# A change to a kernel

A Trainium2 kernel in raw Bass. Each change is traced through the code before it is run; then its result is given, and at the end why.

## The inputs

From the reference program:

~~~python
kernel_name = 'mk_macaron_d4_jaxref_r8_cdd0c4'
~~~

The reference program's inputs, by name, type and shape:

~~~text
L0_attn_x: float32 [16, 256, 128]
L0_attn_wq: float32 [128, 128]
L0_attn_bq: float32 [128]
L0_attn_wk: float32 [128, 128]
L0_attn_bk: float32 [128]
L0_attn_wv: float32 [128, 128]
L0_attn_bv: float32 [128]
L0_attn_wo: float32 [128, 128]
L0_attn_bo: float32 [128]
L0_ffn_router_w: float32 [128, 8]
L0_ffn_router_b: float32 [8]
L0_ffn_w1: float32 [8, 128, 1024]
L0_ffn_b1: float32 [8, 1024]
L0_ffn_w2: float32 [8, 512, 128]
L0_ffn_b2: float32 [8, 128]
L1_attn_Wq: float32 [128, 128]
L1_attn_Wk: float32 [128, 128]
L1_attn_Wv: float32 [128, 128]
L1_attn_Wo: float32 [128, 128]
L1_attn_bo: float32 [128]
L1_ffn_router_w: float32 [64, 128]
L1_ffn_w_gate: float32 [64, 128, 96]
L1_ffn_w_up: float32 [64, 128, 96]
L1_ffn_w_down: float32 [64, 96, 128]
L1_ffn_ws_gate_up: float32 [128, 192]
L1_ffn_ws_down: float32 [96, 128]
L2_attn_W_Q: float32 [128, 1024]
L2_attn_W_K: float32 [128, 1024]
L2_attn_W_V: float32 [128, 1024]
L2_attn_W_fc: float32 [1024, 128]
L2_attn_gamma: float32 [128]
L2_attn_beta: float32 [128]
L2_ffn_Wr: float32 [48, 128]
L2_ffn_W1: float32 [48, 4, 128, 128]
L2_ffn_b1: float32 [48, 4, 128]
L2_ffn_W2: float32 [48, 4, 128, 32]
L2_ffn_b2: float32 [48, 4, 32]
L3_attn_W_q: float32 [128, 128]
L3_attn_W_k: float32 [128, 128]
L3_attn_W_v: float32 [128, 128]
L3_attn_W_o: float32 [128, 128]
L3_ffn_w1_w: float32 [512, 128]
L3_ffn_w1_s: float32 [512]
L3_ffn_w2_w: float32 [512, 128]
L3_ffn_w2_s: float32 [512]
L3_ffn_h1_w: float32 [512, 512]
L3_ffn_h1_s: float32 [512]
L3_ffn_h2_w: float32 [512, 512]
L3_ffn_h2_s: float32 [512]
L3_ffn_w3_w: float32 [128, 512]
L3_ffn_w3_s: float32 [128]
~~~

## The kernel

This version passes the check below. Parts that the changes do not touch are left out, as marked.

~~~python
from contextlib import ExitStack, contextmanager
import concourse.bass as bass
from concourse import mybir
F32 = mybir.dt.float32
BF16 = mybir.dt.bfloat16
U32 = mybir.dt.uint32
ALU = mybir.AluOpType
ACT = mybir.ActivationFunctionType
AX = mybir.AxisListType
P = 128
D = 128
B, N = 16, 256
TOKENS = B * N
TILES = TOKENS // P
CT = 4
CW = CT * P
CHUNKS = TILES // CT
class Signal:
    def __init__(self, sem, ahead):
        self.sem = sem
        self.ahead = ahead
    def past(self, n):
        return n + 1 + self.ahead
class Stage:
# ... lines 25 to 32 left out
    def sig(self, name, ahead=0):
        s = Signal(self.ctx.enter_context(self.nc.semaphore(self.prefix + name)), ahead)
        self.made.append(s)
        return s
# ... lines 37 to 39 left out
    def reset_pool_dmas(self, pool):
        nums = [s.sem.num for s in self.pools]
        pool.dma_reset(range(min(nums), max(nums) + 1))
    def sb(self, name, shape, dt=F32):
        return self.ctx.enter_context(self.nc.sbuf_tensor(self.prefix + name, shape, dt))
    def ps(self, name, shape, dt=F32):
        return self.ctx.enter_context(self.nc.psum_tensor(self.prefix + name, shape, dt))
    def ready(self):
        nums = [s.sem.num for s in self.made]
        self.nc.sync.sem_clear(range(min(nums), max(nums) + 1))
        if self.pools:
            nums = [s.sem.num for s in self.pools]
# ... lines 52 to 62 left out
class Core:
    def __init__(self, nc, ctx, inputs, out):
# ... lines 65 to 67 left out
        def sb(name, shape, dt=F32):
            return ctx.enter_context(nc.sbuf_tensor(name, shape, dt))
# ... lines 70 to 75 left out
        self.ident = sb("ident", [P, P])
# ... lines 77 to 80 left out
        self.xnt = sb("xnt", [P, 2, CW])
        self.all_xn = sb("all_xn", [P, TILES, D])
        self.rows_dram = nc.dram_tensor("rows_dram", (TOKENS, D), F32, kind="Internal").ap()
        self.table_dram = nc.dram_tensor("table_dram", (TOKENS + 64, D + 68), F32, kind="Internal").ap()
        self.acc_dram = nc.dram_tensor("acc_dram", (4 * (TOKENS + 64), D), F32, kind="Internal").ap()
# ... lines 86 to 91 stand in the diff
    s.tp_banks = tp_banks
    s.xn_ready = s.sig("xn_ready")
    s.tp_ready = s.sig("tp_ready", 2)
    s.xnt_ready = s.sig("xnt_ready", 2)
    s.scale_ready = s.sig("scale_ready")
    s.var_ready = s.sig("var_ready")
    s.tp = s.ps("tp", [P, tp_banks, CW])
def ln_scales_dve(dve, core, s, ln_eps=1e-5):
# ... lines 100 to 115 left out
def ln_scales_pool(pool, core, s, chunks=range(CHUNKS)):
# ... lines 117 to 120 left out
def ln_dve(dve, core, s, c, u, copied=None):
# ... lines 122 to 127 left out
        last = dve.tensor_scalar(core.xn[:, u, j, :], core.x[:, bass.ds(t, 1), :],
                                 core.mean[:, bass.ds(t, 1)], core.rstd[:, bass.ds(t, 1)],
                                 ALU.subtract, ALU.mult)
    last.then_inc(s.xn_ready.sem, 1)
def ln_pe(pe, core, s, c, u):
    pe.wait_ge(s.xn_ready.sem, s.xn_ready.past(c))
    pe.wait_ge(s.xnt_ready.sem, s.xnt_ready.past(c - s.tp_banks))
    for j in range(CT):
        last = pe.transpose(s.tp[:, u % s.tp_banks, j * P:(j + 1) * P], core.xn[:, u, j, :], core.ident[:, :])
    last.then_inc(s.tp_ready.sem, 1)
def ln_act(act, core, s, c, u):
    act.wait_ge(s.tp_ready.sem, s.tp_ready.past(c))
    act.activation(core.xnt[:, u, :], s.tp[:, u % s.tp_banks, :], ACT.Copy).then_inc(s.xnt_ready.sem, 1)
def new_sums_dve(dve, core, c, tiles=range(CT)):
    for j in tiles:
        t = c * CT + j
        last = dve.bn_stats(core.sums[:, bass.ds(t, 1), :], core.x[:, bass.ds(t, 1), :])
    return last
def each_pair(eng, first, last, body):
    assert first % 2 == 0 and last % 2 == 0
    with eng.Fori(first // 2, last // 2) as pair:
# ... lines 149 to 156 left out
HEADS = 16
# ... lines 158 to 174 left out
        self.earlier = s.sb("earlier", [P, P])
# ... lines 176 to 179 left out
        self.after = s.sb("after", [P, TILES], BF16)
# ... lines 181 to 183 left out
def l0_ffn(core, held, load):
# ... lines 185 to 190 left out
    with stage(nc) as s:
# ... lines 192 to 271 left out
        y_done = s.sig("y_done")
# ... lines 273 to 348 left out
        def _(dve):
# ... lines 350 to 377 left out
            for c in range(CHUNKS):
# ... lines 379 to 385 left out
                dve.tensor_tensor(rows(logits, c * CT, CT), yp[:, 0:CT * EXPERTS].rearrange("p (t e) -> p t e", e=EXPERTS),
                                  rb[:, :].unsqueeze(1).to_broadcast([P, CT, EXPERTS]), ALU.add).then_inc(logits_kept.sem, 1)
# ... lines 388 to 444 left out
            dve.tensor_tensor(slot_id[:, :, 1, :], slot_hot[:, :, :],
                              held.after[:, :].unsqueeze(2).to_broadcast([P, TILES, SLOTS]), ALU.mult).then_inc(tile_ids.sem, 1)
# ... lines 447 to 478 left out
            def add(i):
                dve.wait_ge(y_done.sem, y_done.past(i))
                xi = xg[:, bass.ds(i, 1), 0:D]
                dve.tensor_tensor(xi, yp[:, 0:P].unsqueeze(1), xi, ALU.add).then_inc(y_taken.sem, 1)
# ... lines 483 to 500 left out
        def _(act):
            for c in range(CHUNKS):
                ln_act(act, core, s, c, c % 2)
            def fill_xs(i, u, half, more):
                act.wait_ge(gathered[u].sem, half * 16 + 16 * (more + 1))
# ... lines 506 to 509 left out
            def keep_xst(i, u):
                act.wait_ge(xt_done.sem, xt_done.past(i))
                act.activation(xst[:, u, :], xt, ACT.Copy).then_inc(xst_kept.sem, 1)
# ... lines 513 to 516 left out
            act.activation(slot_id[:, :, 0, :], slot_hot[:, :, :], ACT.Copy, scale=held.part[:, 0:1]).then_inc(part_ids.sem, 1)
# ... lines 518 to 523 left out
            def body(i, u, before, after, half):
# ... lines 525 to 531 left out
                act.activation(ht[:, u, :, :], htp[:, u, :, :], ACT.Copy, scale=0.5).then_inc(ht_kept.sem, 1)
# ... lines 533 to 542 left out
        def _(pe):
# ... lines 544 to 546 left out
            for c in range(CHUNKS):
                if c + 1 < CHUNKS:
                    ln_pe(pe, core, s, c + 1, 1 - c % 2)
                pe.wait_ge(s.xnt_ready.sem, s.xnt_ready.past(c))
# ... lines 551 to 574 left out
            def turn(i, u):
                pe.wait_ge(xs_ready.sem, xs_ready.past(i))
                pe.wait_ge(xst_kept.sem, xst_kept.past(i - 1))
                pe.transpose(xt, xs[:, u, 0:D], core.ident[:, :]).then_inc(xt_done.sem, 1)
# ... lines 579 to 610 left out
def l0_attn(core):
    nc, w = core.nc, core.w
    NT = N // P
# ... lines 614 to 617 left out
    with stage(nc) as s:
# ... lines 619 to 637 left out
        ot = s.sb("ot", [P, NT, P])
# ... lines 639 to 646 left out
        filled = s.sig("filled")
# ... lines 648 to 651 left out
        xnt_ready = s.sig("xnt_ready")
# ... lines 653 to 659 left out
        o_ready = s.sig("o_ready")
        o_turned = s.sig("o_turned")
        ot_kept = s.sig("ot_kept")
        y_done = s.sig("y_done")
        x_added = s.sig("x_added")
# ... lines 665 to 755 left out
            def add(b):
                xs = rows(core.x, b * NT, NT)
                dve.wait_ge(y_done.sem, y_done.past(b))
                dve.tensor_tensor(xs, xs, back[:, 1, :, :], ALU.add).then_inc(x_added.sem, 1)
                dve.drain()
                for t in range(NT):
                    dve.bn_stats(core.sums[:, bass.ds(b * NT + t, 1), :], core.x[:, bass.ds(b * NT + t, 1), :])
# ... lines 763 to 823 left out
        def _(pe):
# ... lines 825 to 851 left out
            def out_product(b):
                pe.wait_ge(ot_kept.sem, ot_kept.past(b))
                for t in range(NT):
                    pe.matmul(back[:, 1, t, :], ot[:, t, :], wo[:, :], start=True, stop=False)
                    last = pe.matmul(back[:, 1, t, :], ones_b[:, :], bias3[:, 3 * P:4 * P], start=False, stop=True)
                last.then_inc(y_done.sem, 1)
# ... lines 858 to 884 left out
def l1_ffn(core):
    nc, w = core.nc, core.w
    EXPERTS, _, F = w["L1_ffn_w_gate"].shape
    CAP = 64
    PAIRS = EXPERTS // 2
    TOP = 8
    RING = 4
    HALF = TILES // 2
    ROUNDS = CAP // TOP
    GROUP = 4
# ... lines 895 to 899 left out
    with stage(nc) as s:
# ... lines 901 to 937 left out
        both = s.sb("both", [EXPERTS, 2 * CAP])
# ... lines 939 to 955 left out
        tp = s.ps("tp", [P, 2, CW])
# ... lines 957 to 969 left out
        xnt_ready = s.sig("xnt_ready")
# ... lines 971 to 998 left out
        y_done = s.sig("y_done")
# ... lines 1000 to 1097 left out
        def _(dve):
# ... lines 1099 to 1195 left out
            pairs = lambda t: t[:, :].rearrange("p (n u) -> p u n", u=2)
# ... lines 1197 to 1237 left out
        def _(act):
# ... lines 1239 to 1250 left out
            def exp(c):
                act.wait_ge(shifted.sem, shifted.past(c))
                here = table_rows[:, c * CT:(c + 1) * CT, D:D + EXPERTS]
# ... lines 1254 to 1388 left out
def l1_attn(core):
# ... lines 1390 to 1392 left out
    with stage(nc) as s:
# ... lines 1394 to 1398 left out
        kn = s.sb("kn", [P, CT, P])
        qt = s.sb("qt", [P, CT, P])
# ... lines 1401 to 1421 left out
        y_done = s.sig("y_done")
        x_added = s.sig("x_added", 1)
# ... lines 1424 to 1434 left out
        def _(dve):
# ... lines 1436 to 1443 left out
            def invert(c, u):
                dve.wait_ge(exp_done.sem, exp_done.past(2 * c + 1))
                dve.reciprocal(ksum[:, u, :], ksum[:, u, :])
                dve.reciprocal(qsum[:, u, :], qsum[:, u, :])
                dve.drain()
                dve.tensor_scalar(ksum[:, u, :], ksum[:, u, :], CTX_SCALE, None, ALU.mult)
# ... lines 1450 to 1512 left out
        def _(pe):
# ... lines 1514 to 1533 left out
            def body(c, u, ahead=2):
# ... lines 1535 to 1562 left out
                last.then_inc(y_done.sem, 1)
# ... lines 1564 to 1568 left out
def l2_ffn(core, held=None):
    nc, w = core.nc, core.w
    EXPERTS, S, _, _ = w["L2_ffn_W1"].shape
    K = D // S
    CAP = int(1.5 * TOKENS / EXPERTS)
# ... lines 1574 to 1576 left out
    LANES = 32
# ... lines 1578 to 1585 left out
    with stage(nc) as s:
# ... lines 1587 to 1608 left out
        before = s.sb("before", [P, CAP // 2])
# ... lines 1610 to 1636 left out
        tp = s.ps("tp", [P, 2, CW])
# ... lines 1638 to 1644 left out
        filled = s.sig("filled")
# ... lines 1646 to 1651 left out
        xnt_ready = s.sig("xnt_ready")
# ... lines 1653 to 1671 left out
        y_done = s.sig("y_done")
# ... lines 1673 to 1684 left out
        def _(sp):
# ... lines 1686 to 1692 left out
            sp.wait_ge(filled.sem, 1)
# ... lines 1694 to 1711 left out
            def move(g):
                sp.wait_ge(best_found.sem, best_found.past(g))
                sp.dma_start(other[0:LANES, :, :], lists[LANES:2 * LANES, :, :]).then_inc(moved.sem, 16)
                sp.dma_start(other[2 * LANES:3 * LANES, :, :], lists[3 * LANES:P, :, :]).then_inc(moved.sem, 16)
            def move2(g):
                sp.wait_ge(sorted_ready.sem, sorted_ready.past(g))
                sp.dma_start(other2[:, :, :], merge[2 * LANES:3 * LANES, 1, :, :]).then_inc(moved2.sem, 16)
            move(0)
            move2(0)
            for n in range(EXPERTS - RING):
                sp.wait_ge(y_done.sem, y_done.past(n))
# ... lines 1723 to 1734 left out
        def _(pool):
            ln_scales_pool(pool, core, s, range(2))
            pool.memset(zero[:, :, :], 0.0).then_inc(filled.sem, 1)
# ... lines 1738 to 1744 left out
            def gather(n):
                if n in (0, LANES):
                    pool.wait_ge(index_ready.sem, index_ready.past(n // LANES))
# ... lines 1748 to 1768 left out
        def _(dve):
# ... lines 1770 to 1815 left out
            def sort_step(j):
                n = 3 * LANES
                far = CAP // 2 >> j
                def half(buf, field, side):
# ... lines 1820 to 1861 left out
            def place(g):
                dve.wait_ge(slots_turned.sem, slots_turned.past(g))
                first, count = GROUPS[g]
                here = slice(first, first + count)
# ... lines 1866 to 1902 left out
            for q in range(4):
                dve.wait_ge(acc_loaded[q].sem, 32)
                c8 = slice(q * 8, (q + 1) * 8)
# ... lines 1906 to 1910 left out
        def _(act):
            act.wait_ge(wr_turned.sem, 1)
            act.activation(wr[:, 0:EXPERTS], lp[:, 0, 0:EXPERTS], ACT.Copy)
            act.activation(wr[:, EXPERTS:2 * LANES], lp[:, 0, 0:2 * LANES - EXPERTS], ACT.Copy)
            act.activation(b1[:, :, :], lp[:, 1, 0:S * EXPERTS].rearrange("p (j e) -> p j e", e=EXPERTS), ACT.Copy).then_inc(wr_kept.sem, 1)
            def keep_logits(i):
                act.wait_ge(routed.sem, routed.past((i // 2 + 1) * CHUNKS - 2 + i % 2))
                act.activation(lt[:, i // 2, i % 2, :], lp[:, i, :], ACT.Copy).then_inc(logits_kept.sem, 1)
            for c in range(CHUNKS):
                act.wait_ge(tp_ready.sem, tp_ready.past(c))
                act.activation(xnt[:, c, :], tp[:, c % 2, :], ACT.Copy).then_inc(xnt_ready.sem, 1)
            for i in range(4):
                keep_logits(i)
            if held:
                for (m, ob, _, _), loaded in zip(held.mats, raw_loaded):
                    act.wait_ge(loaded.sem, 32)
                    for o in range(ob):
                        last = act.activation(raw[m][:, o, :], raw[m][:, o, :], ACT.Copy, scale=scl[m][:, o:o + 1])
                    last.then_inc(raw_scaled.sem, 1)
                n = 0
                for m, ob, width, half in held.mats:
                    for o in range(ob if width > P else 1):
                        act.wait_ge(raw_turned.sem, raw_turned.past(n))
                        to = held.wt[m][:, 0, :].rearrange("p (q i) -> p q i", q=4) if width == P else held.wt[m][:, :, o * P:(o + 1) * P]
                        act.activation(to, hu[:, n % 2, :].rearrange("p (q i) -> p q i", q=4), ACT.Copy, scale=half).then_inc(wt_kept.sem, 1)
# ... lines 1936 to 1939 left out
            def turn(n):
# ... lines 1941 to 1943 left out
                act.activation(xgt[:, n % 2, :], tp[:, 0, 0:P], ACT.Copy).then_inc(xt_kept.sem, 1)
            def gelu(n):
                u = n % 2
                act.wait_ge(h_done.sem, h_done.past(n))
                if n >= 2:
                    act.wait_ge(y_done.sem, y_done.past(n - 2))
# ... lines 1950 to 1952 left out
            def keep(n):
                u = n % 2
                if n in (0, LANES):
                    act.wait_ge(index_ready.sem, index_ready.past(n // LANES))
                act.wait_ge(y_done.sem, y_done.past(n))
                if n >= RING:
                    act.wait_ge(added[u].sem, 16 * ((n - RING) // 2 + 1))
                act.activation(yo[:, n % RING, :].rearrange("p (j c) -> p j c", j=S),
                               lp[:, u, :].rearrange("p (j c) -> p j c", j=S)[:, :, 0:K], ACT.Copy,
# ... lines 1962 to 1974 left out
        def _(pe):
            pe.wait_ge(w_loaded.sem, 32)
            pe.transpose(lp[:, 0, 0:EXPERTS], wr_raw[:, :], core.ident[0:EXPERTS, 0:EXPERTS])
            for j in range(S):
                last = pe.transpose(lp[:, 1, j * EXPERTS:(j + 1) * EXPERTS], b1_raw[:, j * P:(j + 1) * P], core.ident[0:EXPERTS, 0:EXPERTS])
            last.then_inc(wr_turned.sem, 1)
            def turn_x(c):
                pe.wait_ge(xn_ready.sem, xn_ready.past(c))
                if c >= 2:
                    pe.wait_ge(xnt_ready.sem, xnt_ready.past(c - 2))
                for j in range(CT):
                    last = pe.transpose(tp[:, c % 2, j * P:(j + 1) * P], core.all_xn[:, c * CT + j, :], core.ident[:, :])
                last.then_inc(tp_ready.sem, 1)
            def route(g, c):
                lanes = slice(c // 2 * LANES, (c // 2 + 1) * LANES)
                pe.matmul(lp[lanes, 2 * g + c % 2, :], wr[:, g * LANES:(g + 1) * LANES], xnt[:, c, :],
# ... lines 1991 to 1993 left out
            for c in range(CHUNKS):
                if c + 1 < CHUNKS:
                    turn_x(c + 1)
                pe.wait_ge(xnt_ready.sem, xnt_ready.past(c))
# ... lines 1998 to 2000 left out
            def turn_slots(g):
                pe.wait_ge(listed.sem, listed.past(g))
                for a in range(2):
                    last = pe.transpose(slots(g)[:, a, :], final[:, a, :], core.ident[0:LANES, 0:LANES])
                last.then_inc(slots_turned.sem, 1)
            if held:
                n = 0
                for k, (m, ob, width, _) in enumerate(held.mats):
                    pe.wait_ge(raw_scaled.sem, raw_scaled.past(k))
                    for o in range(ob if width > P else 1):
                        pe.wait_ge(wt_kept.sem, wt_kept.past(n - 2))
                        for q in range(4):
                            block_of = raw[m][:, q, :] if width == P else raw[m][:, o, q * P:(q + 1) * P]
                            last = pe.transpose(hu[:, n % 2, q * P:(q + 1) * P], block_of, core.ident[:, :])
# ... lines 2015 to 2022 left out
            def turn(n):
# ... lines 2024 to 2026 left out
                pe.transpose(tp[:, 0, 0:P], xg[:, n % RING, :], core.ident[:, :]).then_inc(xt_done.sem, 1)
# ... lines 2028 to 2036 left out
            def down(n):
# ... lines 2038 to 2044 left out
                pe.matmul(lp[:, u, :].rearrange("p (j c) -> p j c", j=S)[:, :, 0:K], ones_b[:, :],
                          b2[:, n, :].rearrange("p (j c) -> p j c", j=S), start=False, stop=True).then_inc(y_done.sem, 1)
# ... lines 2047 to 2057 left out
def l2_attn(core):
    nc, w = core.nc, core.w
    HV = 64
    PAIRS = w["L2_attn_W_Q"].shape[1] // P
    HALVES = PAIRS * P // CW
    PH = CW // P
# ... lines 2064 to 2069 stand in the diff
        wk = s.sb("wk", [P, PAIRS * P])
        wv = s.sb("wv", [P, PAIRS * P])
        wfc = s.sb("wfc", [P, PAIRS, P])
        gamma = s.sb("gamma", [P, P])
        beta = s.sb("beta", [P, P])
# ... lines 2075 to 2083 stand in the diff
        rm = s.sb("rm", [P, NT, 2])
        rv = s.sb("rv", [P, NT])
        rd = s.sb("rd", [P, NT])
        power = s.sb("power", [P, NT])
        pj = s.ps("pj", [P, 2, CW])
        kn = s.ps("kn", [P, 4, CW])
        y = s.ps("y", [P, 2, NT, P])
        w_loaded = s.sig("w_loaded")
        vectors_loaded = s.sig("vectors_loaded")
        filled = s.sig("filled")
        projected = s.sig("projected")
# ... lines 2095 to 2105 stand in the diff
        rd_ready = s.sig("rd_ready")
        s.ready()
        block = s.ctx.enter_context(nc.Block())
        @block.sync
        def _(sp):
            for t, m in ((wq, "W_Q"), (wk, "W_K"), (wv, "W_V")):
                sp.dma_start(t[:, :], w[f"L2_attn_{m}"]).then_inc(w_loaded.sem, 16)
# ... lines 2113 to 2122 stand in the diff
                pool.wait_ge(rv_ready.sem, rv_ready.past(b))
# ... lines 2124 to 2141 stand in the diff
                    dve.tensor_scalar(r[:, i, t, :], core.x[:, bass.ds(j, 1), :], core.mean[:, bass.ds(j, 1)],
                                      core.rstd[:, bass.ds(j, 1)], ALU.subtract, ALU.mult)
                dve.drain()
                dve.wait_ge(y_done.sem, y_done.past(n))
                dve.tensor_tensor(r[:, i, :, :], r[:, i, :, :], y[:, i, :, :], ALU.add).then_inc(x_added.sem, 1)
                dve.drain()
                for t in range(NT):
                    dve.bn_stats(rs[:, t, :], r[:, i, t, :])
                dve.drain()
                for t in range(NT):
                    dve.bn_aggr(rm[:, t, :], rs[:, t, :])
                dve.drain()
                dve.tensor_scalar(rv[:, :], rm[:, :, 1], 1e-5, None, ALU.add).then_inc(rv_ready.sem, 1)
                dve.wait_ge(rd_ready.sem, rd_ready.past(n))
                for t in range(NT):
                    dve.tensor_scalar(r[:, i, t, :], r[:, i, t, :], rm[:, t, 0:1], rd[:, t:t + 1], ALU.subtract, ALU.mult)
                dve.drain()
                for v, op in ((gamma, ALU.mult), (beta, ALU.add)):
                    dve.tensor_tensor(r[:, i, :, :], r[:, i, :, :], v[:, :].unsqueeze(1).to_broadcast([P, NT, P]), op)
                    dve.drain()
                xs = rows(core.x, n * NT, NT)
                dve.tensor_tensor(xs, xs, r[:, i, :, :], ALU.add)
                dve.drain()
                for t in range(NT):
                    dve.bn_stats(core.sums[:, bass.ds(n * NT + t, 1), :], core.x[:, bass.ds(n * NT + t, 1), :])
            ln_scales_dve(dve, core, s)
            ln_dve(dve, core, s, 0, 0)
# ... lines 2169 to 2218 stand in the diff
                if 0 in pairs:
                    pe.wait_ge(s.xnt_ready.sem, s.xnt_ready.past(c))
                for p in pairs:
                    if p == 1:
                        pe.wait_ge(v_kept.sem, v_kept.past(8 * c - 1))
                    else:
# ... lines 2225 to 2247 stand in the diff
                            pe.wait_ge(v_kept.sem, v_kept.past(8 * c + 4 * i + n - 1))
# ... lines 2249 to 2255 stand in the diff
                        for a in range(2):
                            h = 2 * p + a
# ... lines 2258 to 2286 stand in the diff
            pe.wait_ge(filled.sem, filled.past(0))
# ... lines 2288 to 2319 stand in the diff
        self.HB = self.HID // P
        HB, HID = self.HB, self.HID
        self.mats = [("w1", HB, P, 1.0), ("w2", HB, P, 1.0), ("h1", HB, HID, 1.0), ("h2", HB, HID, 1.0),
                     ("w3", 1, HID, 0.5)]
# ... lines 2324 to 2328 left out
def l3_ffn(core, held, first):
# ... lines 2330 to 2332 left out
    HALF = HB // 2
    LAYERS = ("h1", "h2")
    READS = 7
    with stage(nc) as s:
# ... lines 2337 to 2365 left out
        y_done = s.sig("y_done")
        x_added = s.sig("x_added", 2)
# ... lines 2368 to 2370 left out
        def bank(n):
# ... lines 2372 to 2377 left out
        def _(dve):
# ... lines 2379 to 2390 left out
            def layer(c, k, src):
                b11, b12, b21, b22 = (quad(src, i, n) for i in range(2) for n in range(2))
# ... lines 2393 to 2408 left out
                dve.tensor_tensor(c11[:, :, :], p1[:, :, :], bank(1), ALU.add).then_inc(taken.sem, 1)
                dve.wait_ge(product_done.sem, product_done.past(at + 2))
                dve.tensor_tensor(u2[:, :, :], p1[:, :, :], bank(4), ALU.add).then_inc(taken.sem, 1)
                dve.drain()
                dve.wait_ge(product_done.sem, product_done.past(at + 3))
                dve.tensor_tensor(u3[:, :, :], u2[:, :, :], bank(2), ALU.add).then_inc(taken.sem, 1)
                dve.drain()
                dve.wait_ge(product_done.sem, product_done.past(at + 4))
                dve.tensor_tensor(c22[:, :, :], u3[:, :, :], bank(3), ALU.add).then_inc(taken.sem, 1)
                dve.tensor_tensor(u4[:, :, :], u2[:, :, :], bank(3), ALU.add).then_inc(taken.sem, 1)
                dve.wait_ge(product_done.sem, product_done.past(at + 5))
                dve.tensor_tensor(c21[:, :, :], u3[:, :, :], bank(0), ALU.add).then_inc(taken.sem, 1)
                dve.drain()
                dve.wait_ge(product_done.sem, product_done.past(at + 6))
                dve.tensor_tensor(c12[:, :, :], u4[:, :, :], bank(1), ALU.add).then_inc(taken.sem, 1)
            def body(c, u, more=True):
# ... lines 2425 to 2433 left out
                dve.wait_ge(y_done.sem, y_done.past(c))
                xs = rows(core.x, c * CT, CT)
                dve.tensor_tensor(xs, xs, y[:, u, :, :], ALU.add).then_inc(x_added.sem, 1)
                dve.wait_ge(x_added.sem, x_added.past(c))
# ... lines 2438 to 2442 left out
        def _(act):
            ln_act(act, core, s, 0, 0)
            def body(c, u, more=True):
# ... lines 2446 to 2448 left out
                if more:
                    ln_act(act, core, s, c + 1, 1 - u)
                for k, h in ((0, hb), (1, hc)):
                    act.wait_ge(product_done.sem, product_done.past(14 * c + 7 * k))
                    act.activation(p1[:, :, :], bank(0), ACT.Copy).then_inc(p1_kept.sem, 1)
# ... lines 2454 to 2460 left out
        def _(pe):
            ln_pe(pe, core, s, 0, 0)
            def product(weights, src, n):
                for o in range(HALF):
                    for f in range(HALF):
                        last = pe.matmul(bank(n)[:, o, :], weights[:, f, o * P:(o + 1) * P], src[:, f, :],
                                         start=f == 0, stop=f == HALF - 1)
                last.then_inc(product_done.sem, 1)
            def layer(c, k, src):
                m = LAYERS[k]
                b11, b12, b21, b22 = (quad(src, i, n) for i in range(2) for n in range(2))
                s1, s2, s3, s4 = (mix[m][:, n, :, :] for n in range(4))
                before, now, gelu, ready = 2 * READS * c + READS * (k - 1), 2 * READS * c + READS * k, 8 * c, 8 * c + 4 * k
# ... lines 2474 to 2476 left out
                else:
                    pe.wait_ge(gelu_done.sem, gelu_done.past(gelu))
                    pe.wait_ge(taken.sem, taken.past(before + 5))
# ... lines 2480 to 2482 left out
                else:
                    pe.wait_ge(gelu_done.sem, gelu_done.past(gelu + 2))
                    pe.wait_ge(taken.sem, taken.past(before + 6))
# ... lines 2486 to 2499 left out
            def body(c, u, more=True):
                pe.wait_ge(s.xnt_ready.sem, s.xnt_ready.past(c))
# ... lines 2502 to 2514 left out
                pe.wait_ge(x_added.sem, x_added.past(c - 2))
# ... lines 2516 to 2523 left out
                last.then_inc(y_done.sem, 1)
# ... lines 2525 to 2527 left out
def l3_attn(core):
    nc, w = core.nc, core.w
    NT = N // P
# ... lines 2531 to 2538 left out
    HALF = HEADS // 2
# ... lines 2540 to 2543 left out
    with stage(nc) as s:
# ... lines 2545 to 2563 left out
        den = s.sb("den", [P, NT, HEADS])
        o = s.sb("o", [P, NT, P])
        ot = s.sb("ot", [P, NT, P])
# ... lines 2567 to 2598 left out
        o_turned = s.sig("o_turned", 2)
        o_ready = s.sig("o_ready")
        o_turned2 = s.sig("o_turned2")
        ot_kept = s.sig("ot_kept")
        y_done = s.sig("y_done")
        x_added = s.sig("x_added", 2)
# ... lines 2605 to 2610 left out
        def _(sp):
# ... lines 2612 to 2623 left out
            def load(c, u, i, free=True):
# ... lines 2625 to 2629 left out
                sp.dma_start(kx[0:ROWS, slot, :, :].rearrange("r h t -> r (h t)"),
                             k_dram[slot].rearrange("a d h t -> (a d) (h t)").unsqueeze(1).to_broadcast([TERMS * DH, TERMS, HEADS * N])).then_inc(kq_loaded[slot].sem, 16)
# ... lines 2632 to 2640 left out
            sp.dma_start(kx[ROWS:ALL_ROWS, :, :, :].rearrange("p u h t -> p (u h t)").rearrange("p (n t) -> p n t", t=CW),
                         ones[:, :].unsqueeze(1).to_broadcast([TERMS, SLOTS * HEADS * N // CW, CW])).then_inc(ones_loaded.sem, 16)
# ... lines 2643 to 2682 left out
        def _(dve):
# ... lines 2684 to 2698 left out
            def largest(b, i, n):
                t, pairs = n // HALF, n % HALF
                dve.wait_ge(sa_done.sem, sa_done.past(STEPS * b + n))
                dve.tensor_reduce(mx[:, i, t, 2 * pairs:2 * pairs + 2], sa[:, n % 2, :, :], AX.X, ALU.max).then_inc(max_done.sem, 1)
# ... lines 2703 to 2712 left out
            def normalise(b, t):
                dve.wait_ge(o_turned.sem, o_turned.past(NT * b + t))
                dve.reciprocal(den[:, t, :], mt[:, :, DH])
                dve.drain()
                dve.tensor_tensor(o[:, t, :].rearrange("p (h e) -> p h e", h=HEADS), mt[:, :, 0:DH],
                                  den[:, t, :].unsqueeze(2).to_broadcast([P, HEADS, DH]), ALU.mult).then_inc(o_ready.sem, 1)
            def add(b):
                xs = rows(core.x, b * NT, NT)
                dve.wait_ge(y_done.sem, y_done.past(b))
                dve.tensor_tensor(xs, xs, mb[:, 1, :].rearrange("p (t e) -> p t e", t=NT), ALU.add).then_inc(x_added.sem, 1)
                dve.drain()
                for t in range(NT):
                    dve.bn_stats(core.sums[:, bass.ds(b * NT + t, 1), :], core.x[:, bass.ds(b * NT + t, 1), :])
            dve.memset(ones[:, :], 1.0).then_inc(ones_ready.sem, 1)
            dve.memset(m3[:, :, :, TERMS:, :], 0.0)
            dve.tensor_copy(ident_b[:, :], core.ident[:, :]).then_inc(ident_ready.sem, 1)
# ... lines 2729 to 2742 left out
            def body(c, u, before, after):
                for i in range(2):
                    b = 2 * c + i
                    prev, more = i or before, i == 0 or after
# ... lines 2747 to 2766 left out
        def _(act):
            def keep(c, n):
                act.wait_ge(projected.sem, projected.past(2 * c + n))
                act.wait_ge(split_done.sem, split_done.past(2 * c + n - 2))
                act.activation(proj[:, n, :], pj[:, :], ACT.Copy, scale=1.0 / DH ** 0.5 if n else 1.0).then_inc(pj_kept.sem, 1)
# ... lines 2772 to 2775 left out
            def keep_nm(b, i):
                act.wait_ge(nm_turned.sem, nm_turned.past(b))
                act.activation(nm[:, i, :], nm_ps[:, :], ACT.Copy).then_inc(nm_kept.sem, 1)
            def keep_ob(b, half):
                act.wait_ge(av_done.sem, av_done.past(BURSTS * b + (half + 1) * (BURSTS // 2) - 1))
                act.wait_ge(o_turned.sem, o_turned.past(NT * b - 1))
                act.activation(oc[:, half, :], ob[:, half, :], ACT.Copy).then_inc(ob_kept.sem, 1)
            def keep_ot(b):
                act.wait_ge(o_turned2.sem, o_turned2.past(b))
                act.activation(ot[:, :, :], mb[:, 0, :].rearrange("p (t e) -> p t e", t=NT), ACT.Copy).then_inc(ot_kept.sem, 1)
# ... lines 2786 to 2797 left out
            def body(c, u, before, after):
                for i in range(2):
                    b = 2 * c + i
                    prev, more = i or before, i == 0 or after
# ... lines 2802 to 2822 left out
        def _(pe):
# ... lines 2824 to 2831 left out
            def row_scores(b, slot, n):
                t, pairs = n // HALF, n % HALF
# ... lines 2834 to 2852 left out
            def values(b, u, i, m):
                quad, k = m // 2, m % 2
                half, cols = quad // 2, slice(quad % 2 * N, (quad % 2 + 1) * N)
# ... lines 2856 to 2876 left out
            def out_product(b):
                pe.wait_ge(ot_kept.sem, ot_kept.past(b))
                for t in range(NT):
                    last = pe.matmul(mb[:, 1, t * P:(t + 1) * P], ot[:, t, :], wt["W_o"][:, :], start=True, stop=True)
                last.then_inc(y_done.sem, 1)
# ... lines 2882 to 2909 left out
            def body(c, u, before, after):
                for i in range(2):
                    b = 2 * c + i
                    slot, other = 2 * u + i, 2 * (1 - u) + i
                    prev, more = i or before, i == 0 or after
# ... lines 2915 to 2968 left out
            last_b = 2 * CHUNKS - 1
# ... lines 2970 to 3015 left out
        core = Core(nc, ctx, inputs, out)
# ... lines 3017 to 3047 left out
~~~

## The check

Each version is built for the chip and then run in the instruction-level simulator with its race detector on. The run must end, and the outputs must be finite and agree with the reference within bounds. A version can fail by a data race, a semaphore race, a deadlock, NaN or inf, wrong values, a read of memory that it has not written, or a refusal by the build. The simulator fills memory that was never written with NaN and refuses most reads of bytes that still belong to an earlier tile. The race detector takes semaphore waits and drains, with what follows from them, as order. Queue order serves between TensorE's matmuls and transposes, except in the row-tile case below; on another engine it does not order a compute instruction's write after an earlier compute instruction's read, whatever the distance. It also counts as data races, when nothing orders them, two engines on one PSUM bank and 32-partition quadrant, reads included; two matmuls from different row tiles of one tiling mode into one bank and quadrant; and two Pool instructions in which different Q7 cores both read or both write the same 16 partitions, the cores being counted from each operand's start partition. A wait on an engine's compute instruction covers its earlier compute instructions. Most reads of SBUF or PSUM bytes last written under another tensor's name are refused, padding included.

## Change 1, to the kernel above

~~~diff
--- before.py
+++ after.py
@@ -86,6 +86,7 @@
         self.k_dram = nc.dram_tensor("k_dram", (4, 3, D // 16, 16, N), BF16, kind="Internal").ap()
         self.q_dram = nc.dram_tensor("q_dram", (4, D // 16, 3, 16, N), BF16, kind="Internal").ap()
         self.parts_dram = nc.dram_tensor("parts_dram", (2, 2, 3, D, CW), BF16, kind="Internal").ap()
+        self.share_dram = nc.dram_tensor("share_dram", (8, CW), F32, kind="Internal").ap()
         self.x_dram = nc.dram_tensor("x_dram", (TOKENS + 1, D + 8), F32, kind="Internal").ap()
         self.y_dram = nc.dram_tensor("y_dram", (TOKENS + 1 + (TILES + 7) * P, D + 8), F32, kind="Internal").ap()
 def ln_signals(s, tp_banks=2):
@@ -2064,6 +2065,8 @@
     NT = N // P
     GROUP = PAIRS // 2
     HW1 = HV + 1
+    LANES = 32
+    COLS = P // LANES
     with stage(nc) as s:
         ln_signals(s, 1)
         wq = s.sb("wq", [P, PAIRS * P])
@@ -2075,9 +2078,11 @@
         qt = s.sb("qt", [P, 2, PAIRS, CW])
         ks = s.sb("ks", [P, NT, PAIRS * P])
         vs = s.sb("vs", [P, NT, 2 * PAIRS, HW1])
-        kvs = s.sb("kvs", [P, PAIRS, HW1])
-        den = s.sb("den", [P, 2, 2, GROUP])
-        o = s.sb("o", [P, NT, PAIRS, P])
+        kvs = s.sb("kvs", [P, PAIRS, P])
+        kss = s.sb("kss", [P, PAIRS, LANES])
+        den = s.sb("den", [P, CW])
+        share = s.sb("share", [P, PAIRS, N])
+        num = s.sb("num", [P, PAIRS, N])
         ot = s.sb("ot", [P, PAIRS, N])
         r = s.sb("r", [P, 2, NT, P])
         rs = s.sb("rs", [P, NT, 6])
@@ -2095,11 +2100,16 @@
         act_kept = s.sig("act_kept", 1)
         v_kept = s.sig("v_kept", 1)
         kv_done = s.sig("kv_done")
-        kvs_ready = s.sig("kvs_ready", 2)
-        nd_done = s.sig("nd_done")
-        o_turned = s.sig("o_turned")
-        ot_kept = s.sig("ot_kept", 1)
-        o_ready = s.sig("o_ready", 2)
+        kvs_ready = s.sig("kvs_ready")
+        kss_ready = s.sig("kss_ready")
+        den_done = s.sig("den_done")
+        den_kept = s.sig("den_kept", 1)
+        den_inverted = s.sig("den_inverted")
+        share_stored = s.sig("share_stored")
+        share_loaded = s.sig("share_loaded")
+        num_done = s.sig("num_done")
+        num_kept = s.sig("num_kept", 4)
+        ot_ready = s.sig("ot_ready")
         y_done = s.sig("y_done")
         x_added = s.sig("x_added", 1)
         rv_ready = s.sig("rv_ready")
@@ -2113,10 +2123,19 @@
             sp.dma_start(wfc[:, :, :], w["L2_attn_W_fc"].rearrange("(a p) n -> p a n", p=P)).then_inc(w_loaded.sem, 16)
             for t, m in ((gamma, "gamma"), (beta, "beta")):
                 sp.dma_start(t[:, :], w[f"L2_attn_{m}"].partition_broadcast(P)).then_inc(vectors_loaded.sem, 16)
+            with sp.Fori(0, B) as b:
+                sp.wait_ge(den_inverted.sem, den_inverted.past(b))
+                sp.dma_start(core.share_dram, den[0:P:LANES // 2, :]).then_inc(share_stored.sem, 16)
+                sp.wait_ge(share_stored.sem, b * 16 + 16)
+                for a in range(2):
+                    sp.dma_start(share[a * HV:(a + 1) * HV, :, :].rearrange("p (j q) n -> p j (q n)", j=COLS),
+                                 core.share_dram.rearrange("(j a) m -> a j m", a=2)[a].unsqueeze(0).to_broadcast([HV, COLS, CW])).then_inc(share_loaded.sem, 16)
         @block.gpsimd
         def _(pool):
             ln_scales_pool(pool, core, s)
             pool.memset(vs[:, :, :, HV:HW1], 1.0).then_inc(filled.sem, 1)
+            pool.memset(kss[:, :, :], 0.0).then_inc(filled.sem, 1)
+            pool.memset(kvs[:, :, :], 0.0).then_inc(filled.sem, 1)
             pool.memset(power[:, :], -0.5)
             pool.drain()
             with pool.Fori(0, B) as b:
@@ -2124,18 +2143,17 @@
                 pool.tensor_tensor(rd[:, :], rv[:, :], power[:, :], ALU.pow).then_inc(rd_ready.sem, 1)
         @block.vector
         def _(dve):
-            def divide(c, i, m):
-                g, t = m // NT, m % NT
-                bank = 2 - m % 2 * 2
-                dve.wait_ge(nd_done.sem, nd_done.past(4 * (2 * c + i) + m))
-                src = kn[:, bank:bank + 2, 0:GROUP * HW1].rearrange("p a (n v) -> p a n v", v=HW1)
-                dve.tensor_scalar(den[:, m % 2, :, :], src[:, :, :, HV], 1e-8, None, ALU.add)
-                dve.drain()
-                dve.reciprocal(den[:, m % 2, :, :], den[:, m % 2, :, :])
-                dve.drain()
-                dve.tensor_tensor(o[:, t, g * GROUP:(g + 1) * GROUP, :].rearrange("p n (a v) -> p a n v", a=2),
-                                  src[:, :, :, 0:HV],
-                                  den[:, m % 2, :, :].unsqueeze(3).to_broadcast([P, 2, GROUP, HV]), ALU.mult).then_inc(o_ready.sem, 1)
+            def invert(b):
+                dve.wait_ge(den_done.sem, den_done.past(b))
+                dve.tensor_scalar(den[:, :], s.tp[:, 0, :], 1e-8, None, ALU.add).then_inc(den_kept.sem, 1)
+                dve.drain()
+                dve.reciprocal(den[:, :], den[:, :]).then_inc(den_inverted.sem, 1)
+            def divide(b):
+                dve.wait_ge(share_loaded.sem, b * 32 + 32)
+                for h in range(2):
+                    here = slice(h * GROUP, (h + 1) * GROUP)
+                    dve.wait_ge(num_kept.sem, num_kept.past(4 * b + 2 * h + 1))
+                    dve.tensor_tensor(ot[:, here, :], num[:, here, :], share[:, here, :], ALU.mult).then_inc(ot_ready.sem, 1)
             def add(n, i):
                 for t in range(NT):
                     j = n * NT + t
@@ -2169,50 +2187,62 @@
             dve.wait_ge(vectors_loaded.sem, 32)
             def body(c, u, before, after):
                 for i in range(2):
-                    for m in range(4):
-                        divide(c, i, m)
+                    b = 2 * c + i
+                    invert(b)
                     if i == 0 and after:
                         ln_dve(dve, core, s, c + 1, 1 - u)
                     if i or before:
-                        add(2 * c + i - 1, 1 - i)
+                        add(b - 1, 1 - i)
+                    divide(b)
             each_chunk(dve, body)
             add(2 * CHUNKS - 1, 1)
         @block.scalar
         def _(act):
-            def keep_q(c, u):
-                for p in range(PAIRS):
+            def keep_q(c, u, pairs=range(PAIRS)):
+                for p in pairs:
                     act.wait_ge(projected.sem, projected.past(24 * c + p))
                     act.activation(qt[:, u, p, :], pj[:, p % 2, :], ACT.Sigmoid).then_inc(act_kept.sem, 1)
             def keep_kv(c, i, g):
                 act.wait_ge(kv_done.sem, kv_done.past(4 * c + 2 * i + g))
-                act.activation(kvs[:, g * GROUP:(g + 1) * GROUP, :],
-                               kn[:, g, 0:GROUP * HW1].rearrange("p (n v) -> p n v", v=HW1), ACT.Copy).then_inc(kvs_ready.sem, 1)
+                for a in range(2):
+                    rows_a = slice(a * HV, (a + 1) * HV)
+                    last = act.activation(kss[rows_a, g * GROUP:(g + 1) * GROUP, a * LANES // 2],
+                                          kn[rows_a, g, 0:GROUP * HW1].rearrange("p (n v) -> p n v", v=HW1)[:, :, HV], ACT.Copy)
+                last.then_inc(kss_ready.sem, 1)
+                for a in range(2):
+                    rows_a = slice(a * HV, (a + 1) * HV)
+                    last = act.activation(kvs[rows_a, g * GROUP:(g + 1) * GROUP, rows_a],
+                                          kn[rows_a, g, 0:GROUP * HW1].rearrange("p (n v) -> p n v", v=HW1)[:, :, 0:HV], ACT.Copy)
+                last.then_inc(kvs_ready.sem, 1)
+            def keep_num(b, half):
+                for k in range(2):
+                    m = 2 * half + k
+                    act.wait_ge(num_done.sem, num_done.past(4 * b + m))
+                    act.activation(num[:, 2 * m:2 * m + 2, :], kn[:, (2 + m) % 4, :].rearrange("p (a n) -> p a n", a=2),
+                                   ACT.Copy).then_inc(num_kept.sem, 1)
             ln_act(act, core, s, 0, 0)
             keep_q(0, 0)
+            act.wait_ge(filled.sem, filled.past(2))
             def body(c, u, before, after):
                 for i in range(2):
+                    b = 2 * c + i
                     for t in range(NT):
                         for h in range(HALVES):
                             n = t * HALVES + h
                             act.wait_ge(projected.sem, projected.past(24 * c + 8 + 8 * i + 2 * n))
                             act.activation(ks[:, t, h * CW:(h + 1) * CW], pj[:, 0, :], ACT.Sigmoid).then_inc(act_kept.sem, 1)
-                            if i or before:
-                                act.wait_ge(o_turned.sem, o_turned.past(4 * (2 * c + i - 1) + n))
-                                act.activation(ot[:, h * PH:(h + 1) * PH, t * P:(t + 1) * P],
-                                               s.tp[:, 0, :].rearrange("p (a n) -> p a n", n=P), ACT.Copy).then_inc(ot_kept.sem, 1)
                             act.wait_ge(projected.sem, projected.past(24 * c + 8 + 8 * i + 2 * n + 1))
                             act.activation(vs[:, t, 2 * h * PH:2 * (h + 1) * PH, 0:HV],
                                            pj[:, 1, :].rearrange("p (a v) -> p a v", v=HV), ACT.Copy).then_inc(v_kept.sem, 1)
                     for g in range(2):
                         keep_kv(c, i, g)
-                if after:
-                    ln_act(act, core, s, c + 1, 1 - u)
-                    keep_q(c + 1, 1 - u)
+                    if i and after:
+                        ln_act(act, core, s, c + 1, 1 - u)
+                    for half in range(2):
+                        keep_num(b, half)
+                        if i and after:
+                            keep_q(c + 1, 1 - u, range(4 * half, 4 * half + 4))
             each_chunk(act, body)
-            for n in range(4):
-                act.wait_ge(o_turned.sem, o_turned.past(4 * (2 * CHUNKS - 1) + n))
-                act.activation(ot[:, n % HALVES * PH:(n % HALVES + 1) * PH, n // HALVES * P:(n // HALVES + 1) * P],
-                               s.tp[:, 0, :].rearrange("p (a n) -> p a n", n=P), ACT.Copy).then_inc(ot_kept.sem, 1)
         @block.tensor
         def _(pe):
             def q_groups(c, u, pairs=range(PAIRS)):
@@ -2225,23 +2255,13 @@
                         pe.wait_ge(act_kept.sem, act_kept.past(16 * c + max(p - 2, -1)))
                     pe.matmul(pj[:, p % 2, :], wq[:, p * P:(p + 1) * P], core.xnt[:, u, :],
                               start=True, stop=True).then_inc(projected.sem, 1)
-            def turn_quad(b, n):
-                t, h = n // HALVES, n % HALVES
-                if n == 0:
-                    pe.wait_ge(o_ready.sem, o_ready.past(4 * b + 3))
-                pe.wait_ge(ot_kept.sem, ot_kept.past(4 * b + n - 1))
-                for a in range(PH):
-                    last = pe.transpose(s.tp[:, 0, a * P:(a + 1) * P], o[:, t, h * PH + a, :], core.ident[:, :])
-                last.then_inc(o_turned.sem, 1)
-            def kv_groups(c, u, i, prev):
+            def kv_groups(c, u, i):
                 for t in range(NT):
                     x_tile = core.xnt[:, u, (i * NT + t) * P:(i * NT + t + 1) * P]
                     for h in range(HALVES):
                         n = t * HALVES + h
                         pe.wait_ge(act_kept.sem, act_kept.past(16 * c + 8 + 4 * i + n - 1 - (i == 0 and n == 0)))
                         pe.matmul(pj[:, 0, :], x_tile, wk[:, h * CW:(h + 1) * CW], start=True, stop=True).then_inc(projected.sem, 1)
-                        if prev:
-                            turn_quad(2 * c + i - 1, n)
                         if i == 0 and n == 0:
                             pe.wait_ge(act_kept.sem, act_kept.past(16 * c + 7))
                         else:
@@ -2249,7 +2269,7 @@
                         pe.matmul(pj[:, 1, :], x_tile, wv[:, h * CW:(h + 1) * CW], start=True, stop=True).then_inc(projected.sem, 1)
             def kv_products(c, i, g):
                 if g == 0:
-                    pe.wait_ge(o_ready.sem, o_ready.past(4 * (2 * c + i) - 1))
+                    pe.wait_ge(num_kept.sem, num_kept.past(4 * (2 * c + i) - 1))
                 for n in range(GROUP):
                     p = g * GROUP + n
                     for t in range(NT):
@@ -2258,29 +2278,38 @@
                             last = pe.matmul(kn[a * HV:(a + 1) * HV, g, n * HW1:(n + 1) * HW1],
                                              ks[:, t, h * HV:(h + 1) * HV], vs[:, t, h, :], start=t == 0, stop=t == NT - 1)
                 last.then_inc(kv_done.sem, 1)
-            def q_products(c, u, i, m):
-                g, t = m // NT, m % NT
-                bank = 2 - m % 2 * 2
+            def denominators(c, u, i, ln):
                 b = 2 * c + i
-                pe.wait_ge(kvs_ready.sem, kvs_ready.past(2 * b + (0 if m == 0 else 1)))
-                if m != 1:
-                    pe.wait_ge(o_ready.sem, o_ready.past(4 * b + m - 2))
-                for n in range(GROUP):
-                    p = g * GROUP + n
+                pe.wait_ge(kss_ready.sem, kss_ready.past(2 * b + 1))
+                if ln:
+                    pe.wait_ge(s.xnt_ready.sem, s.xnt_ready.past(c + 1))
+                pe.wait_ge(den_kept.sem, den_kept.past(b - 1))
+                for q in range(2):
+                    for j in range(COLS):
+                        last = pe.matmul(s.tp[j * LANES:(j + 1) * LANES, 0, q * N:(q + 1) * N], kss[:, 2 * j + q, :],
+                                         qt[:, u, 2 * j + q, i * N:(i + 1) * N], start=True, stop=True)
+                last.then_inc(den_done.sem, 1)
+            def numerators(c, u, i, half):
+                b = 2 * c + i
+                pe.wait_ge(kvs_ready.sem, kvs_ready.past(2 * b + half))
+                if half == 0:
+                    pe.wait_ge(num_kept.sem, num_kept.past(4 * b - 3))
+                for k in range(2):
+                    m = 2 * half + k
                     for a in range(2):
-                        rows_a = slice(a * HV, (a + 1) * HV)
-                        last = pe.matmul(kn[:, bank + a, n * HW1:(n + 1) * HW1], qt[rows_a, u, p, i * N + t * P:i * N + (t + 1) * P],
-                                         kvs[rows_a, p, :], start=True, stop=True)
-                last.then_inc(nd_done.sem, 1)
-            def out_product(b, i, t, pairs=range(PAIRS)):
-                if t == 0:
-                    pe.wait_ge(ot_kept.sem, ot_kept.past(4 * b + 3))
-                    pe.wait_ge(x_added.sem, x_added.past(b - 1))
-                for p in pairs:
-                    last = pe.matmul(y[:, i, t, :], ot[:, p, t * P:(t + 1) * P], wfc[:, p, :],
-                                     start=p == 0, stop=p == PAIRS - 1)
-                if t == NT - 1 and PAIRS - 1 in pairs:
-                    last.then_inc(y_done.sem, 1)
+                        p = 2 * m + a
+                        last = pe.matmul(kn[:, (2 + m) % 4, a * N:(a + 1) * N], kvs[:, p, :], qt[:, u, p, i * N:(i + 1) * N],
+                                         start=True, stop=True)
+                    last.then_inc(num_done.sem, 1)
+            def out_product(b, i):
+                pe.wait_ge(x_added.sem, x_added.past(b - 1))
+                for t in range(NT):
+                    for p in range(PAIRS):
+                        if t == 0 and p % GROUP == 0:
+                            pe.wait_ge(ot_ready.sem, ot_ready.past(2 * b + p // GROUP))
+                        last = pe.matmul(y[:, i, t, :], ot[:, p, t * P:(t + 1) * P], wfc[:, p, :],
+                                         start=p == 0, stop=p == PAIRS - 1)
+                last.then_inc(y_done.sem, 1)
             ln_pe(pe, core, s, 0, 0)
             pe.wait_ge(w_loaded.sem, 64)
             q_groups(0, 0)
@@ -2288,32 +2317,23 @@
             def body(c, u, before, after):
                 for i in range(2):
                     b = 2 * c + i
-                    prev = i or before
-                    kv_groups(c, u, i, prev)
-                    if prev:
-                        out_product(b - 1, 1 - i, 0)
+                    kv_groups(c, u, i)
                     pe.wait_ge(act_kept.sem, act_kept.past(16 * c + 11 + 4 * i))
                     pe.wait_ge(v_kept.sem, v_kept.past(8 * c + 3 + 4 * i))
                     for g in range(2):
                         kv_products(c, i, g)
                     if i and after:
+                        pe.wait_ge(den_kept.sem, den_kept.past(b - 1))
                         ln_pe(pe, core, s, c + 1, 1 - u)
-                    for m in range(2):
-                        q_products(c, u, i, m)
-                    if prev:
-                        out_product(b - 1, 1 - i, 1)
-                    if i and after:
-                        q_groups(c + 1, 1 - u, range(0, 4))
-                    for m in range(2, 4):
-                        q_products(c, u, i, m)
-                    if i and after:
-                        q_groups(c + 1, 1 - u, range(4, 8))
+                    if i or before:
+                        out_product(b - 1, 1 - i)
+                    denominators(c, u, i, i and after)
+                    for half in range(2):
+                        numerators(c, u, i, half)
+                        if i and after:
+                            q_groups(c + 1, 1 - u, range(4 * half, 4 * half + 4))
             each_chunk(pe, body)
-            last_b = 2 * CHUNKS - 1
-            for n in range(4):
-                turn_quad(last_b, n)
-            for t in range(NT):
-                out_product(last_b, 1, t)
+            out_product(2 * CHUNKS - 1, 1)
 class L3Weights:
     def __init__(self, s):
         self.HID = 512
~~~

### Trace

1. Hunks in order.
 - Core: new DRAM tensor `share_dram` (8, 512) F32.
 - Constants `LANES = 32`, `COLS = 4`.
 - SBUF: `kvs` becomes [128,8,128]; new `kss` [128,8,32], `share`, `num` [128,8,256]; `den` becomes [128,512]; `o` is removed.
 - Signals: `nd_done`, `o_turned`, `ot_kept`, `o_ready` go; `kss_ready`, `den_*`, `share_*`, `num_*`, `ot_ready` arrive.
 - SP: a 16-trip loop storing `den` and loading `share`.
 - Pool: zero memsets of `kss` and `kvs`, `filled` now reaching 3.
 - DVE: `invert`, new `divide`, new body order.
 - ACT: `keep_kv` into block-diagonal form, `keep_num`.
 - PE: `denominators` into the `tp` bank, `numerators` into `kn`, unsplit `out_product`, no turning.

2. Space. Added per partition: kvs 4096, kss 1024, den 2048, share 8192, num 8192 = 23552. Removed: 2080 + 64 + 8192 = 10336. Growth is 13216 bytes. The stage's large tiles come to about 100 KiB; other held tiles are left out, so no full total can be formed. PSUM is unchanged: tp 1, pj 2, kn 4, y 1 = 8 banks.

3. Does the layout compute the old result? `kv_products` leaves rows 64a+d, columns v and column 64 = key sum. ACT copies key sums to `kss[rows_a, pair, 16a]` and values to `kvs[rows_a, pair, rows_a]`. A denominator matmul takes [128,32] by [128,256] into `tp[32j:32j+32, 0, 256q:256q+256]`, so row 32j+16a holds head 2(2j+q)+a. Other rows are zero, become 1e-8, then 1e8: finite. `den[0:P:16]` gives 8 rows, index 2j+a. The load selects `[a]` from "(j a) m", shape [4,512], into `share[64a..]` as "p j (q n)", pair 2j+q. The match is exact. The numerator with block-diagonal `kvs` gives row 64a+v, column token, which is the old transposed `ot`. Values agree.

4. Are all bytes written first? `kss` and `kvs` off-blocks come from Pool; ACT runs `act.wait_ge(filled.sem, filled.past(2))`, value 3, all three memsets, and PE reads after `kss_ready`/`kvs_ready`. The four 32-row groups cover all of tp, so `den` is full. The two loads cover 128 partitions by 8 pairs. `num` gets pairs 2m, 2m+1 for m 0..3. PE's older `filled.past(0)` needs only the first memset, which is first in Pool order.

5. Legality. Output starts 0, 32, 64, 96 with M=32 are column tiles, and all contractions are K=128, so no two row tiles meet. The removed `q_products` took the K=64 ones away. ACT operands start at 0 or 64 with equal input and output rows. DVE `invert` has one PSUM input. The strided partition slice is dim 0 of a DMA; the one-row-step rule of the Trainium skill (SBUF) concerns compute engines, and for DMA it says only that partitions come from dim 0. `num` outputs are two halves of one 2 KiB bank, each a complete start/stop group; a later `start` clears bits, not data (the Trainium skill, PSUM).

6. The tp bank: PE, ACT and DVE all use it. b=0: `ln_act(0)` reads it, and PE's `q_groups(0,0)` passes `s.xnt_ready.past(0)`, so denominators(0) follow. b=1 with `after`: PE waits `den_kept.past(0)` = 2 (start 1, one increment), then transposes; `denominators` then waits `xnt_ready.past(c+1)` for ACT's copy. b=2: `den_kept.past(1)` covers DVE's read. b=15: no ln, `den_kept.past(14)`. No two engines overlap.

7. The kn banks. m uses (2+m)%4: 2,3,0,1. `kv_products` of b writes 0,1 after `num_kept.past(4b-1)`; b=0 gives 4, the signal's `ahead`. Numerators half 0 write 2,3 after `num_kept.past(4b-3)`, the last m=1. Half 1 writes 0,1 after `kvs_ready.past(2b+1)`, and ACT's kss copies precede that increment. Is ACT reading m=2 while PE writes m=3? Banks 0 and 1, distinct.

8. Could the operands of the products be overwritten early? ACT's next `keep_kv` waits for `kv_done` of b+1, which PE raises after denominators and numerators of b. For `qt`, chunk c+1 writes slot 1-u, last read in chunk c-1, and `projected` comes later on PE. Same-engine rewrites of `kss` and `num` pass through the same PE waits.

9. The share round trip. SP at b waits `den_inverted` b+1, stores, waits `share_stored` 16b+16, issues two loads. Could the store of b+1 overwrite `share_dram` or `den` change during it? DVE's `divide(b)` waits `share_loaded` 32b+32 before `invert(b+1)` writes `den`, and SP waits for that inversion. Loads of b+1 into `share` come after `den_inverted` b+2, which covers the multiplies of `divide(b)`. At b=15 the totals are 256 and 512. No later increment can fill an earlier wait. The reciprocal follows `dve.drain()`.

10. `ot` and `num`. `divide(b)` writes `ot` after `add(b-1)` waited `y_done.past(b-1)`, so PE's reads are over. ACT's `num` of b+1 waits `num_done`, raised after PE's `out_product(b)` waited `ot_ready.past(2b+1)`. So DVE's reads are done. `divide` half h waits num_kept 4b+2h+1, the right pairs.

11. y: both slots share a bank. `out_product(b)` waits `x_added.past(b-1)`, so DVE's read precedes. Its pair waits, 2b at p=0 and 2b+1 at p=4, cover both multiplies. The last call handles 15, followed by `add(15)`.

12. Deadlock? PE at b needs `ot_ready` of b-1; DVE needs share and `num_kept` of b-1, all from PE's previous trip. Then denominators(b) free `invert(b)`, `add(b-1)`, then numerators free `divide(b)`. ACT with `i and after`: keep_kv, ln_act, keep_num half 0, keep_q 0..3, half 1, keep_q 4..7; PE emits the matching order. q p=2 needs p=0 kept, available after num half 0. `projected` stays 24 and `act_kept` 16 per chunk. No cycle appears.

13. Removed waits: `o_ready` guarded kn banks, replaced by `num_kept`; `ot_kept` guarded tp and ot, replaced by `den_kept` and `ot_ready`. `ln_dve` now follows `invert(2c)`, whose `den_done` lies after the earlier chunk's transposes.

14. No fault survives. The riskiest access is the reuse of `den`, `share_dram` and `share` across trips, closed by `dve.wait_ge(share_loaded.sem, b * 32 + 32)` preceding the next `invert`. Residual risk lies in the strided DMA slice and unseen lines. The forecast is a pass.

Verdict before the run: it passes the check (chance of passing: 86 in 100).

### Result

The version passed the check. It also gave the right result on a Trainium2 chip.

## Why change 1 passed

A near version failed with a data race:

~~~text
PsumBankConflict: PSUM bank conflict (core 0): Activation READ(s10_kn) and the earlier DVE READ(s10_kn) both use PSUM bank 3, partitions 0-31, and nothing orders them: the earlier instruction is DVE instruction #2124 and engine Activation is only synchronized with DVE instructions through #2123.
Prior Instruction I-12323 : DVE TensorCopy wait:S[s10_kv_done]>=1 out=[dt.float32@s10_kss_set:[[256, 64], [32, 4]]] in=[dt.float32@s10_kn_set+64:[[2048, 64], [65, 4]]] 
Current Instruction I-13293 : ACT Activation wait:S[s10_kv_done]>=1 out=[dt.float32@s10_kvs_set:[[1024, 64], [128, 4], [1, 64]]] in=[dt.float32@s10_kn_set:[[2048, 64], [65, 4], [1, 64]], 0, 1, 0] func=ActivationFunctionType.Copy 
~~~

From that version to this one:

~~~diff
--- before.py
+++ after.py
@@ -2144,12 +2144,4 @@
         @block.vector
         def _(dve):
-            def sum_keys(b):
-                for g in range(2):
-                    dve.wait_ge(kv_done.sem, kv_done.past(2 * b + g))
-                    for a in range(2):
-                        rows_a = slice(a * HV, (a + 1) * HV)
-                        last = dve.tensor_copy(kss[rows_a, g * GROUP:(g + 1) * GROUP, a * LANES // 2],
-                                               kn[rows_a, g, 0:GROUP * HW1].rearrange("p (n v) -> p n v", v=HW1)[:, :, HV])
-                last.then_inc(kss_ready.sem, 1)
             def invert(b):
                 dve.wait_ge(den_done.sem, den_done.past(b))
@@ -2194,9 +2186,7 @@
             ln_dve(dve, core, s, 0, 0)
             dve.wait_ge(vectors_loaded.sem, 32)
-            dve.wait_ge(filled.sem, filled.past(2))
             def body(c, u, before, after):
                 for i in range(2):
                     b = 2 * c + i
-                    sum_keys(b)
                     invert(b)
                     if i == 0 and after:
@@ -2215,4 +2205,9 @@
             def keep_kv(c, i, g):
                 act.wait_ge(kv_done.sem, kv_done.past(4 * c + 2 * i + g))
+                for a in range(2):
+                    rows_a = slice(a * HV, (a + 1) * HV)
+                    last = act.activation(kss[rows_a, g * GROUP:(g + 1) * GROUP, a * LANES // 2],
+                                          kn[rows_a, g, 0:GROUP * HW1].rearrange("p (n v) -> p n v", v=HW1)[:, :, HV], ACT.Copy)
+                last.then_inc(kss_ready.sem, 1)
                 for a in range(2):
                     rows_a = slice(a * HV, (a + 1) * HV)
@@ -2286,5 +2281,5 @@
             def denominators(c, u, i, ln):
                 b = 2 * c + i
-                pe.wait_ge(kss_ready.sem, kss_ready.past(b))
+                pe.wait_ge(kss_ready.sem, kss_ready.past(2 * b + 1))
                 if ln:
                     pe.wait_ge(s.xnt_ready.sem, s.xnt_ready.past(c + 1))
~~~

The weakest place was the sharing of the `kn` banks. Two extractions follow one `kv_done` increment: column 64 (the key sums) into `kss`, and columns 0 to 63 into `kvs`. Both read bank `g` of `kn` on the same rows.

Here both stand in ACT's `keep_kv`, behind one `act.wait_ge(kv_done.sem, kv_done.past(4 * c + 2 * i + g))`. Every printed reader of `kn` is then on one engine. In the printed lines of `l2_attn`, DVE takes PSUM only from `s.tp` in `invert` and from `y` in `add`. PE rewrites the banks behind `num_kept` or `kvs_ready`.

The near version put the key sums on DVE in `sum_keys`. The message names the pair: DVE TensorCopy I-12323, writing `kss`, and Activation I-13293, writing `kvs`. Both wait `kv_done`>=1 and read bank 3, partitions 0-31. Waiting on the same PE increment does not order them against each other.

The check's text states that two engines on one bank and quadrant race, reads included. The Trainium skill's PSUM page agrees: a ScalarE read against a VectorE read raised the collision on trn2 even on disjoint columns. The ACT `kvs` copy stands in both versions; what protects it here is the removal of the DVE reader. The near version on a chip: not run.

The trace in hindsight. The forecast was right. Step 7 decided most of it: it orders PE's writes of `kn` against ACT's reads and places the kss copies on ACT before `kvs_ready`. It never says that DVE has stopped reading `kn`, which is the point the near version broke; step 14 put the greatest risk in `den` and `share` instead. 

Recounted: 23552 - 10336 = 13216 bytes; `num_kept.past(-1)` = 4; `den_kept.past(0)` = 2; final counts 256 and 512. The result settles the space total that step 2 left open over left-out lines, and the strided slice `den[0:P:LANES // 2, :]` as a DMA source in step 5. The reported chip run settles that slice on the chip too.

To carry over. When copies out of PSUM are divided between ScalarE and VectorE, check that no two of them can read one bank and quadrant together: a common wait on the producing matmul does not order the readers, and different columns do not help.
